# A change to a kernel

A Trainium2 kernel in raw Bass. Each change is traced through the code before it is run; then its result is given, and at the end why.

## The inputs

From the reference program:

~~~python
kernel_name = 'mk_seq_postln_d1_jaxref_r8_02c4b4'
_drawn_inputs = setup_inputs
def setup_inputs(seed: int=0):
    np.random.seed(seed)
    _w = jnp.asarray
    def _L0_attn_setup():
        import jax, jax.numpy as jnp
        import numpy as np
        DIM = 128
        HEADS = 16
        DIM_HEAD = DIM // HEADS
        LATENT = DIM // 4
        SCALE = DIM_HEAD ** (-0.5)
        key = jax.random.key(seed)
        ks = jax.random.split(key, 8)
        B, S = (2, 256)
        init = lambda k, shape, fan_in: jax.random.normal(k, shape, jnp.float32) * fan_in ** (-0.5)
        return {'x': jax.random.normal(ks[0], (B, S, DIM), jnp.float32), 'Wq': init(ks[1], (DIM, DIM), DIM), 'bq': jnp.zeros((DIM,), jnp.float32), 'Wl': init(ks[2], (DIM, LATENT), DIM), 'bl': jnp.zeros((LATENT,), jnp.float32), 'Wk': init(ks[3], (LATENT, DIM), LATENT), 'bk': jnp.zeros((DIM,), jnp.float32), 'Wv': init(ks[4], (LATENT, DIM), LATENT), 'bv': jnp.zeros((DIM,), jnp.float32), 'Wo': init(ks[5], (DIM, DIM), DIM), 'bo': jnp.zeros((DIM,), jnp.float32)}
    _L0_attn_in = _L0_attn_setup()
    def _L0_ffn_setup():
        import jax, jax.numpy as jnp
        import numpy as np
        B, L, H, E, FF, C = (4, 256, 128, 8, 512, 2)
        key = jax.random.key(seed)
        ks = jax.random.split(key, 6)
        s = 0.02
        return {'x': jax.random.normal(ks[0], (B, L, H), dtype=jnp.float32), 'Wg': jax.random.normal(ks[1], (H, E), dtype=jnp.float32) * s, 'W1': jax.random.normal(ks[2], (E, H, FF), dtype=jnp.float32) * s, 'b1': jnp.zeros((E, FF), dtype=jnp.float32), 'W2': jax.random.normal(ks[3], (E, FF, H), dtype=jnp.float32) * s, 'b2': jnp.zeros((E, H), dtype=jnp.float32)}
    _L0_ffn_in = _L0_ffn_setup()
    _d = {'L0_attn_x': _L0_attn_in['x'], 'L0_attn_Wq': _L0_attn_in['Wq'], 'L0_attn_bq': _L0_attn_in['bq'], 'L0_attn_Wl': _L0_attn_in['Wl'], 'L0_attn_bl': _L0_attn_in['bl'], 'L0_attn_Wk': _L0_attn_in['Wk'], 'L0_attn_bk': _L0_attn_in['bk'], 'L0_attn_Wv': _L0_attn_in['Wv'], 'L0_attn_bv': _L0_attn_in['bv'], 'L0_attn_Wo': _L0_attn_in['Wo'], 'L0_attn_bo': _L0_attn_in['bo'], 'L0_ffn_Wg': _L0_ffn_in['Wg'], 'L0_ffn_W1': _L0_ffn_in['W1'], 'L0_ffn_b1': _L0_ffn_in['b1'], 'L0_ffn_W2': _L0_ffn_in['W2'], 'L0_ffn_b2': _L0_ffn_in['b2']}
    _x0 = _d['L0_attn_x']
    _d['L0_attn_x'] = jax.random.normal(jax.random.fold_in(jax.random.key(seed), 1), (16, 256, 128), dtype=_x0.dtype)
    del _x0
    return _d
def setup_inputs(seed=0):
    import zlib
    import numpy as np
    out = dict(_drawn_inputs(seed))
    spreads = {'L0_attn_bq': (0.0, 0.436),
     'L0_attn_bl': (0.0, 0.1),
     'L0_attn_bk': (0.0, 0.8),
     'L0_attn_bv': (0.0, 0.1),
     'L0_attn_bo': (0.0, 0.1),
     'L0_ffn_b1': (0.0, 0.427),
     'L0_ffn_b2': (0.0, 0.1)}
    factors = {}
    for name, (base, spread) in spreads.items():
        noise = np.random.default_rng([zlib.crc32(name.encode()), seed]).standard_normal(out[name].shape)
        drawn = base * np.exp(spread * noise) if base else spread * noise
        out[name] = jnp.asarray(drawn.astype(out[name].dtype))
    for name, factor in factors.items():
        out[name] = (out[name] * factor).astype(out[name].dtype)
    return out
~~~

## The kernel

This version passes the check below. Parts that the changes do not touch are left out, as marked.

~~~python
from contextlib import ExitStack
import concourse.bass as bass
from concourse import mybir
P = 128
ALU = mybir.AluOpType
ACT = mybir.ActivationFunctionType
AX = mybir.AxisListType.X
F32 = mybir.dt.float32
F32R = mybir.dt.float32r
BF16 = mybir.dt.bfloat16
F16 = mybir.dt.float16
I32 = mybir.dt.int32
U32 = mybir.dt.uint32
BATCHES, SEQ, D = 16, 256, 128
HEADS, DH, LATENT = 16, 8, 32
EXPERTS, FF = 8, 512
TOKENS = BATCHES * SEQ
CAPACITY = TOKENS * 2 // EXPERTS
TILES = TOKENS // P
PAIRS = BATCHES // 2
NPART = TILES * EXPERTS
SCALE = DH ** -0.5
EPS = 1e-5
NR = NG = 4
# ... lines 25 to 31 stand in the diff
HOT_PARTS = [TILES // tiles for tiles in HOT_TILES]
EARLY_TURN = (1, 6)
BLOCKS = [[(0, 2)], [(2, 4), (6, 2)]]
TURN_CHUNK = 3
ID_BASE = TOKENS // 2
LAG = 12
T_COLS, LANES = 4, 4
# ... lines 39 to 52 stand in the diff
        at.setdefault(step, []).append((job, 0))
# ... lines 54 to 60 stand in the diff
    for n in range(1, PAIRS):
        for job, step in PREP_STEP.items():
            at.setdefault(32 * (n - 1) + step, []).append((job, n))
        for side in range(2):
# ... lines 65 to 69 left out
        bank = BANK[job[0]]
# ... lines 71 to 75 left out
def due(step, offset):
    b, rest = divmod(step - offset, HEADS)
    return b if rest == 0 and 0 <= b < BATCHES else None
# ... lines 79 to 81 left out
    def next(self):
        self.value += 1
        return self.value
def passed(engine, waits):
    engine.sem_inc(waits, 1)
def post_ln_layer(nc, x, Wq, bq, Wl, bl, Wk, bk, Wv, bv, Wo, bo, Wg, W1, b1, W2, b2, out):
    with ExitStack() as ctx:
        def sb(name, shape, dt=F32):
            return ctx.enter_context(nc.sbuf_tensor(name, shape, dt))
        def psum(name, shape):
            return ctx.enter_context(nc.psum_tensor(name, shape, F32))
        def sem(name):
            return ctx.enter_context(nc.semaphore(name))
# ... lines 95 to 98 left out
        ps_second = banks[:, 5:7]
        ps_pv = banks[:, 7].rearrange("p (r i) -> p r i", r=2)
        ps_up, ps_turn = banks[:, 0:4], banks[:, 4]
        ps_a = ps_job[:, 0]
# ... lines 103 to 109 stand in the diff
        wlk, wlv = sb("wlk", [P, P]), sb("wlv", [P, GATED])
        wo, wg, woT = sb("wo", [P, GATED]), sb("wg", [P, EXPERTS]), sb("woT", [P, P])
        bl_col, bias_in_cols, bias_cols = sb("bl_col", [LATENT, 1]), sb("bias_in_cols", [P, 4]), sb("bias_cols", [P, 2])
# ... lines 113 to 115 left out
        b1_rows, b1_cols = sb("b1_rows", [EXPERTS * FBLK, P]), sb("b1_cols", [P, EXPERTS * FBLK])
        b2_all = sb("b2_all", [P, EXPERTS, D])
        rows = sb("rows", [P, TILES, GATED])
        xT = sb("xT", [P, 2 * SEQ])
        kq_full = sb("kq_full", [P, 2, 2 * SEQ])
        k_full, q_full = kq_full[:, 0], kq_full[:, 1]
        k_hi, k_lo = sb("k_hi", [P, 2 * SEQ], F32R), sb("k_lo", [P, 2 * SEQ], F32R)
# ... lines 123 to 127 left out
        k_pad = sb("k_pad", [P, 2, LANES, T_COLS, 2 * SEQ], F32R)
# ... lines 129 to 134 left out
        o_nat, oT = sb("o_nat", [P, 2, D]), sb("oT", [P, SEQ])
        stats, mv_all = sb("stats", [P, 2, 6]), sb("mv_all", [P, TILES, 2])
        var_eps, rstd = sb("var_eps", [P, 2]), sb("rstd", [P, TILES])
        neg_lg, inverse = sb("neg_lg", [P, 2 * EXPERTS]), sb("inverse", [P, 2 * EXPERTS])
        k_flat = k_pad[:, 0].rearrange("p c t j -> p (c t j)")
        wq_in, wl_in, kv_in, bias_in, out_in, late_in = (
            sem(name) for name in ("wq_in", "wl_in", "kv_in", "bias_in", "out_in", "late_in"))
        x_in = [sem(f"x_in{i}") for i in range(2)]
        ident_made, consts_set, zeroed = sem("ident_made"), sem("consts_set"), sem("zeroed")
        centring_made, gate_made, gate_kept = sem("centring_made"), sem("gate_made"), sem("gate_kept")
        keys_zeroed = [[sem(f"keys_zeroed{i}{c}") for c in range(LANES)] for i in range(2)]
# ... lines 146 to 150 left out
        wlT_copied, wlk_copied, wlv_copied, biases_copied = (
            sem(name) for name in ("wlT_copied", "wlk_copied", "wlv_copied", "biases_copied"))
# ... lines 153 to 161 stand in the diff
        stack_k_in = [[sem(f"stack_k_in{i}{c}") for c in range(LANES)] for i in range(2)]
        shift_in = [sem(f"shift_in{c}") for c in range(LANES)]
        first_full, first_free = sem("first_full"), sem("first_free")
# ... lines 165 to 167 left out
        pool_waits, act_waits = sem("pool_waits"), sem("act_waits")
        indices_set, linked_step = sem("indices_set"), sem("linked_step")
        y_added, var_made, rstd_made, rows_made, lg_made = (
            sem(name) for name in ("y_added", "var_made", "rstd_made", "rows_made", "lg_made"))
        neg_made, powered, plus_made, gates_made, rows_stored = (
# ... lines 173 to 180 stand in the diff
        above, n_above = sb("above", [P, 3]), sb("n_above", [P, 1])
        lo_hi, bounds = sb("lo_hi", [P, 2, EXPERTS]), sb("bounds", [P, 2, EXPERTS])
        hi_col = sb("hi_col", [P, 1])
        part_i, col_i = sb("part_i", [P, 2], I32), sb("col_i", [P, 2, P], I32)
        part_f = sb("part_f", [P, 2])
# ... lines 186 to 197 stand in the diff
        token_i, token_id = sb("token_i", [P, TILES], I32), sb("token_id", [P, TILES])
        def by_group(flat):
# ... lines 200 to 209 left out
        w1_buf = sb("w1_buf", [P, 2, FF])
# ... lines 211 to 214 left out
        w1_hi, w1_lo = (k_flat[:, 1024 * i:1024 * (i + 1)].rearrange("p (s f) -> p s f", s=2)
                        for i in range(2))
# ... lines 217 to 221 left out
        tensor_step, vector_step = sem("tensor_step"), sem("vector_step")
# ... lines 223 to 225 left out
        w1_in, w2_in = ([sem(f"{name}{i}") for i in range(2)] for name in ("w1_in", "w2_in"))
        w1_hi_made, w1_cut, taken_hi_made = sem("w1_hi_made"), sem("w1_cut"), sem("taken_hi_made")
# ... lines 228 to 246 left out
        def copied_out(engine, job):
            engine.wait_ge(job_free[BANK[job[0]]], NUMBER[job] + 1)
# ... lines 249 to 253 left out
        def q_rows(term):
            return slice(32 * term, 32 * term + 32)
        def k_rows(term, c):
# ... lines 257 to 271 stand in the diff
                sp.dma_start(rows[:, 4 * pair:4 * pair + 4, 0:D], x_tiled[:, 4 * pair:4 * pair + 4]
                             ).then_inc(x_in[pair % 2], 16)
            load_x(0)
            sp.dma_start(wq_nat[:], Wq).then_inc(wq_in, 16)
            for i, row in enumerate((bq, bk)):
                for half in range(2):
# ... lines 278 to 284 stand in the diff
                for term in (0, 1):
                    sp.dma_start(q_stack[q_rows(term), 0, side].bitcast(F32), q_hi[:, cols].bitcast(F32)
                                 ).then_inc(first_q_in[side], 16)
                sp.wait_ge(first_q_cut, side + 1)
                sp.dma_start(q_stack[q_rows(2), 0, side].bitcast(F32), q_lo[:, cols].bitcast(F32)
                             ).then_inc(first_q_in[side], 16)
# ... lines 291 to 303 stand in the diff
                sp.dma_start(q_stack[ROWS_1 + c:ROWS_1 + c + 1, b // 2 % 2, b % 2].bitcast(F32),
                             shift_t[:, c].bitcast(F32)).then_inc(shift_in[c], 16)
            def stack_q(pair, side):
                if pair > 1:
                    sp.wait_ge(second_full, 32 * (pair - 1))
# ... lines 309 to 330 left out
            for g in range(LANES * BATCHES):
                pair, ago = divmod(g, 2 * LANES)
# ... lines 333 to 340 stand in the diff
                    elif ago >= 4:
# ... lines 342 to 380 left out
        def _(pool):
# ... lines 382 to 386 left out
            def zero_keys(i, c):
                for t in range(T_COLS):
                    ins = g.memset(k_pad[:, i, c, t].bitcast(F32), 0.0)
                ins.then_inc(keys_zeroed[i][c], 1)
            for c in (1, 3):
                zero_keys(0, c)
# ... lines 393 to 401 stand in the diff
                for side in range(2):
                    for j in range(2):
                        ins = g.memset(v_ones[:, i, side, j], 0.0)
            ins.then_inc(zeroed, 1)
# ... lines 406 to 440 left out
            def split(pair, job, full, hi, lo_, rounded, cut):
                copied_out(pool, (job, pair))
                if job == "q":
                    for sem_in in first_q_in if pair == 1 else stack_q_in[(pair - 1) % 2]:
# ... lines 445 to 451 stand in the diff
                pool.wait_ge(rounded, pair)
                g.tensor_tensor(lo_[:], full, hi[:].bitcast(F32), ALU.subtract).then_inc(cut, 1)
            def normalise_rows(b):
                these = rows[:, 2 * b:2 * b + 2, D:GATED]
# ... lines 456 to 464 left out
                g.tensor_scalar(neg_lg[:], lg[:, 2 * b:2 * b + 2].rearrange("p t e -> p (t e)"), -1.0, 80.0,
                                ALU.mult, ALU.min).then_inc(neg_made, 1)
                for i in range(2):
                    tile = 2 * b + i
# ... lines 469 to 478 stand in the diff
            g.iota(col_i[:, 0], pattern=[[0, 16], [1, EXPERTS]], base=0, channel_multiplier=0).then_inc(indices_set, 1)
            g.iota(col_i[:, 1], pattern=[[1, 16], [0, EXPERTS]], base=0, channel_multiplier=0).then_inc(indices_set, 1)
            g.iota(iota32_i[:], pattern=[[1, 32]], base=0, channel_multiplier=0).then_inc(indices_set, 1)
            g.iota(token_i[:], pattern=[[P, TILES]], base=-ID_BASE, channel_multiplier=1).then_inc(indices_set, 1)
            g.memset(ones_b[:], 1.0).then_inc(indices_set, 1)
# ... lines 484 to 490 stand in the diff
                if pair > 1:
                    normalise_rows(2 * pair - 4)
                copy_v(pair)
                if pair > 1:
# ... lines 495 to 500 stand in the diff
                ids = token_id[:, ts].unsqueeze(2).unsqueeze(3).to_broadcast([P, HOT_TILES[0], GROUPS[0][1], 32])
                g.tensor_tensor(hot_b[0][:, ts], hot_b[0][:, ts], ids, ALU.mult).then_inc(hot_id_made[0], 1)
            pool.wait_ge(found, 1)
            pool.wait_ge(rows_stored, 32 * BATCHES)
# ... lines 505 to 547 left out
        def _(act):
            s = nc.scalar
# ... lines 550 to 559 stand in the diff
                for half in range(2):
                    ins = s.copy(out.rearrange("p (s u d t) -> p s u d t", s=2, u=2, t=T_COLS)[:, half],
                                 nat.rearrange("p (s t u d) -> p s u d t", s=2, t=T_COLS, u=2)[:, half])
                ins.then_inc(done, 1)
# ... lines 564 to 566 left out
            s.copy(xT[:, 0:SEQ], ps_first[:, 0, 0:SEQ]).then_inc(xT_copied[0], 1)
            act.wait_ge(kv_in, 48)
            permute(wkv[:, 0], wk_nat[:], wk_turned)
            def first_hi(side, full, hi, bank, col, done):
# ... lines 571 to 586 stand in the diff
                if kind not in ("max", "woT", "xT", "q", "k", "v", "oT"):
# ... lines 588 to 641 left out
            for part in range(HOT_PARTS[1]):
                act.wait_ge(hot_b_made, HOT_PARTS[0] + part + 1)
                for t in range(part * HOT_TILES[1], (part + 1) * HOT_TILES[1]):
# ... lines 645 to 651 stand in the diff
                    if f == 0 and not (type(n) is int and blk < 2):
                        act.wait_ge(down_full, 4 * n + blk - 1)
                    passed(act, act_waits)
# ... lines 655 to 680 left out
        def _(pe):
# ... lines 682 to 711 left out
            def run_job(job):
# ... lines 713 to 719 left out
                elif kind == "woT":
                    mm = t_.transpose(bank[:, 0:P], wo[:, 0:D], ident)
                elif kind == "wowg":
                    copied_out(pe, ("woT", 0))
                    mm = t_.matmul(bank[:, 0:EXPERTS], woT[:], ident_gate[:, D:GATED], start=True, stop=True)
                elif kind == "bo":
# ... lines 726 to 731 stand in the diff
                        mm = t_.transpose(bank[:, a * P:(a + 1) * P], rows[:, 4 * i + a, 0:D], ident)
                elif kind in ("q", "k"):
                    copied_out(pe, ("xT", i))
                    mm = t_.matmul(bank, wq[:] if kind == "q" else wlk[:], xT[:], start=True, stop=True)
# ... lines 736 to 761 left out
            def first_pass(h):
                b, k = divmod(h, HEADS)
                c, t = divmod(k, T_COLS)
                n, side = divmod(b, 2)
# ... lines 766 to 773 stand in the diff
                    if t == 0 and side == 0:
                        pe.wait_ge(stack_k_in[n % 2][c], loads_before(n))
# ... lines 776 to 820 left out
            for step in range(LAST_STEP + 1):
# ... lines 822 to 825 left out
                if 0 <= step - LAG < STEPS:
                    second_pass(step - LAG)
                for j in range(2):
# ... lines 829 to 846 stand in the diff
            pe.wait_ge(vector_step, stepped.next())
# ... lines 848 to 871 stand in the diff
                if not (type(n) is int and n == 0 and blk == 0):
                    pe.wait_ge(turned_copied, 4 * n + blk)
                for c in range(4):
                    mm = t_.transpose(ps_turn[:, c * P:(c + 1) * P], taken[:, side, 4 * hb + c, 0:D], ident)
# ... lines 876 to 948 left out
        def _(dve):
            v = nc.vector
            for c in (0, 2):
                for t in range(T_COLS):
                    ins = v.memset(k_pad[:, 0, c, t].bitcast(F32), 0.0)
                ins.then_inc(keys_zeroed[0][c], 1)
            dve.wait_ge(wl_turned, 1)
            v.tensor_copy(wlT[:], ps_job[0:LATENT, 1, 0:P]).then_inc(wlT_copied, 1)
            dve.wait_ge(x_turned, 2)
# ... lines 958 to 964 stand in the diff
            def first_lo(side, bank, hi, lo_, hi_made, col, done):
                cols = slice(side * SEQ, (side + 1) * SEQ)
                dve.wait_ge(hi_made, side + 1)
                v.scalar_tensor_tensor(out=lo_[:, cols], in0=bank[:, 0:SEQ], scalar=col, in1=hi[:, cols].bitcast(F32),
                                       op0=ALU.add, op1=ALU.subtract).then_inc(done, 1)
# ... lines 970 to 977 stand in the diff
            v.tensor_copy(wlv[:, D:GATED], ps_pv[:, 1, 0:EXPERTS])
            v.tensor_copy(ident_gate[:, D:GATED], ps_pv[:, 1, 0:EXPERTS]).then_inc(gate_kept, 1)
            v.memset(index[:, EXPERTS:], 0)
            def take_maxima(h):
# ... lines 982 to 986 left out
                v.tensor_reduce(row_max[:, c, 2 * t:2 * t + 2], ps_first[:, h % 3].rearrange("p (i j) -> p i j", i=2),
                                AX, ALU.max).then_inc(first_free, 1)
            def normalised(bank):
                return bank.rearrange("p (g m) -> p g m", m=32)[:, :, 0:2 * (DH + 1)].rearrange(
                    "p g (u m) -> p g u m", u=2)
# ... lines 992 to 1001 stand in the diff
                elif kind == "norm":
                    v.reciprocal(den[:], normalised(bank)[:, :, :, DH]).then_inc(den_done, 1)
# ... lines 1004 to 1016 left out
            def take_stats(b):
                copied_out(dve, ("y", b))
                for i in range(2):
                    v.bn_stats(stats[:, i], rows[:, 2 * b + i, 0:D]).then_inc(stats_done, 1)
            def average(b):
# ... lines 1022 to 1027 stand in the diff
                    n = step - 16
                    for j in range(4):
# ... lines 1030 to 1046 left out
                elif step == 39:
                    dve.wait_ge(linked_step, linked.next())
                    v.tensor_copy(same_eb[:], same_e[:]).then_inc(linked_step, 1)
                elif step == 40:
                    dve.wait_ge(linked_step, linked.next())
                    v.scalar_tensor_tensor(out=before_b[:], in0=col_i[:, 1], scalar=part_f[:, 1:2], in1=same_e[:],
# ... lines 1053 to 1058 stand in the diff
                if step < STEPS:
                    take_maxima(step)
                if due(step, TAIL_STEP["norm"]) is not None:
                    scale_o(due(step, TAIL_STEP["norm"]))
                if due(step, STATS_STEP) is not None:
# ... lines 1064 to 1104 stand in the diff
                dve.wait_ge(linked_step, linked.next())
                v.scalar_tensor_tensor(out=thr[:], in0=widths[:, n, 1:2].to_broadcast([P, 4]), scalar=n_above[:, 0:1],
                                       in1=next_thr[:], op0=ALU.mult, op1=ALU.add).then_inc(linked_step, 1)
                dve.wait_ge(linked_step, linked.next())
# ... lines 1109 to 1112 left out
            dve.wait_ge(linked_step, linked.next())
            v.tensor_scalar(lo_hi[:, 1], ident[:, 0:EXPERTS], hi_col[:, 0:1], None, ALU.mult).then_inc(vector_step, 1)
            dve.wait_ge(vector_step, sent.next())
            dve.wait_ge(tensor_step, read.next())
# ... lines 1117 to 1154 stand in the diff
                v.tensor_scalar(slot_a[group][:], these, 5, None, ALU.arith_shift_right).then_inc(linked_step, 1)
                dve.wait_ge(linked_step, linked.next())
                v.tensor_scalar(slot_b[group][:], these, 31, None, ALU.bitwise_and).then_inc(linked_step, 1)
                dve.wait_ge(linked_step, linked.next())
# ... lines 1159 to 1242 left out
            def two_experts(n, begin, last=False):
                for blk in range(4):
                    if not begin or blk > 1:
                        copy_turned(n, blk)
                    if blk > 1:
                        add_up(n, blk - 2)
# ... lines 1249 to 1254 stand in the diff
            two_experts(0, True)
            with dve.Fori(1, EXPERTS // 2 - 1) as n:
# ... lines 1257 to 1273 left out
def kernel(**inputs):
# ... lines 1275 to 1280 left out
    for name in _INS:
        a = _np.ascontiguousarray(inputs[name])
        arrays[f"in_{name}"] = a
        args.append(nc.dram_tensor(f"in_{name}", a.shape, _mybir.dt.from_np(a.dtype), kind="ExternalInput").ap())
# ... lines 1285 to 1287 left out
~~~

## The check

Each version is built for the chip and then run in the instruction-level simulator with its race detector on. The run must end, and the outputs must be finite and agree with the reference within bounds. A version can fail by a data race, a semaphore race, a deadlock, NaN or inf, wrong values, a read of memory that it has not written, or a refusal by the build. The simulator fills memory that was never written with NaN and refuses most reads of bytes that still belong to an earlier tile.

## Change 1, to the kernel above

~~~diff
--- before.py
+++ after.py
@@ -25,7 +25,7 @@
 TERMS = 3
 GATED = D + EXPERTS
 CHUNKS = CAPACITY // P
-SEARCH_STEPS = 12
+SEARCH_STEPS = 13
 FBLK = FF // P
 GROUPS = [(0, 2), (2, 6)]
 HOT_TILES = [16, 4]
@@ -39,14 +39,15 @@
 STEPS = BATCHES * HEADS
 ROWS_1 = TERMS * 32
 K_TERMS, Q_TERMS = ("hi", "lo", "hi"), ("hi", "hi", "lo")
-BANK = {"max": 0, "woT": 0, "wowg": 0, "bo": 0, "xT": 1, "q": 1, "k": 1, "v": 1, "norm": 1, "oT": 1, "y": 1}
-ONCE_STEP = {"woT": 3, "wowg": 7, "bo": 11}
+BANK = {"max": 0, "woT": 0, "wowg": 0, "bo": 0, "bound": 1, "b1": 1, "xT": 1, "q": 1, "k": 1, "v": 1, "norm": 1, "oT": 1, "y": 1}
+ONCE_STEP = {"woT": 3, "wowg": 7, "bo": 11, "bound": 60, "b1": 220}
 PREP_STEP = {"xT": 4, "q": 10, "k": 12}
 V_STEP = (14, 16)
 TAIL_STEP = {"norm": 34, "oT": 38, "y": 40}
 STATS_STEP, AVERAGE_STEP = 42, 43
-PV_STEP, O_STEP, POWER_STEP = (LAG + 4, LAG + 6), 31, 56
+PV_STEP, O_STEP, POWER_STEP, GATE_STEP = (LAG + 5, LAG + 7), 32, 56, 62
 LAST_STEP = (BATCHES - 1) * HEADS + AVERAGE_STEP
+LATE_GATES = {1: BATCHES - 2, 4: BATCHES - 1}
 def schedule():
     at = {}
     for job, step in ONCE_STEP.items():
@@ -54,7 +55,7 @@
     for side in range(2):
         at.setdefault(2 * side, []).append(("v", side))
     for g in range(LANES * BATCHES):
-        at.setdefault(4 * g + 5, []).append(("max", g))
+        at.setdefault(4 * g + 6, []).append(("max", g))
     for b in range(BATCHES):
         for job, step in TAIL_STEP.items():
             at.setdefault(16 * b + step, []).append((job, b))
@@ -103,7 +104,7 @@
         ident_gate, ones = sb("ident_gate", [P, GATED]), sb("ones", [P, P])
         ident, centring = ident_gate[:, 0:P], sb("centring", [P, P])
         warm = sb("warm", [P, 1])
-        eps_pair, minus_half, minus_one = (sb(name, [P, 2 * EXPERTS]) for name in ("eps_pair", "minus_half", "minus_one"))
+        eps_pair, minus_half = (sb(name, [P, 2 * EXPERTS]) for name in ("eps_pair", "minus_half"))
         wq_nat, wq = sb("wq_nat", [P, P]), sb("wq", [P, P])
         wl, wlT = sb("wl", [P, LATENT]), sb("wlT", [LATENT, P])
         wk_nat, wkv = sb("wk_nat", [LATENT, P]), sb("wkv", [LATENT, 2, P])
@@ -153,9 +154,10 @@
         first_q, first_k, first_q_hi, first_k_hi, first_q_cut, first_k_cut = (
             sem(name) for name in ("first_q", "first_k", "first_q_hi", "first_k_hi", "first_q_cut", "first_k_cut"))
         first_q_in = [sem(f"first_q_in{side}") for side in range(2)]
-        first_k_in = [[sem(f"first_k_in{side}{c}") for c in range(LANES)] for side in range(2)]
+        first_k_in = [[sem(f"first_k_in{c}{side}") if c == 0 or side else None for side in range(2)] for c in range(LANES)]
+        bias_out_in = sem("bias_out_in")
         job_full, job_free = [sem(f"job_full{i}") for i in range(2)], [sem(f"job_free{i}") for i in range(2)]
-        b1_out = sem("b1_out")
+        squared, norm_inverted, bound_made = sem("squared"), sem("norm_inverted"), sem("bound_made")
         rows_biased, logits_biased = sem("rows_biased"), sem("logits_biased")
         q_rounded, k_rounded, q_cut, k_cut = sem("q_rounded"), sem("k_rounded"), sem("q_cut"), sem("k_cut")
         stack_q_in = [[sem(f"stack_q_in{i}{side}") for side in range(2)] for i in range(2)]
@@ -173,8 +175,8 @@
             sem(name) for name in ("neg_made", "powered", "plus_made", "gates_made", "rows_stored"))
         lg = sb("lg", [P, TILES, EXPERTS])
         lgT = sb("lgT", [P, 2 * P])
-        abs_col, abs_row, bound = sb("abs_col", [P, 1]), sb("abs_row", [1, 1]), sb("bound", [1, 1])
-        bound_col = sb("bound_col", [P, 1])
+        gate_square, norm_col = sb("gate_square", [P, P]), sb("norm_col", [P, 1])
+        inverse_norm, bound_col = sb("inverse_norm", [P, 1]), sb("bound_col", [P, 1])
         quarters, widths = sb("quarters", [P, SEARCH_STEPS + 1, 4]), sb("widths", [P, SEARCH_STEPS + 1, 4])
         thr, next_thr = sb("thr", [P, 4]), sb("next_thr", [P, 4])
         counts = sb("counts", [P, 3], BF16)
@@ -186,12 +188,10 @@
         same_e, same_eb = sb("same_e", [P, P]), sb("same_eb", [P, P], BF16)
         before_b = sb("before_b", [P, P], BF16)
         upper_b, ones_b = sb("upper_b", [P, P], BF16), sb("ones_b", [P, P], BF16)
-        gt, ge = sb("gt", [P, TILES, EXPERTS], BF16), sb("ge", [P, TILES, EXPERTS], BF16)
-        tie, sel = sb("tie", [P, TILES, EXPERTS], BF16), sb("sel", [P, TILES, EXPERTS], BF16)
-        gt_sum, gt_all = sb("gt_sum", [P, EXPERTS], BF16), sb("gt_all", [P, EXPERTS])
-        tile_sum = sb("tile_sum", [P, 2, 2], BF16)
-        rank = sb("rank", [P, TILES, EXPERTS])
-        off_slot, slot = sb("off_slot", [P, NPART]), sb("slot", [P, NPART], I32)
+        masks, ge = sb("masks", [P, 2, TILES, EXPERTS], BF16), sb("ge", [P, TILES, EXPERTS], BF16)
+        gt, tie = masks[:, 0], masks[:, 1]
+        tile_sum = sb("tile_sum", [P, 4], BF16)
+        off_slot, slot = sb("off_slot", [P, 2, NPART]), sb("slot", [P, NPART], I32)
         slot_a, slot_b = ([sb(f"{name}{g}", [P, TILES, n], I32) for g, (_, n) in enumerate(GROUPS)]
                           for name in ("slot_a", "slot_b"))
         iota32_i, iota32 = sb("iota32_i", [P, 32], I32), sb("iota32", [P, 32])
@@ -257,15 +257,13 @@
             return slice(32 * term + DH * c, 32 * term + DH * c + DH)
         def loads_before(pair):
             return 16 * TERMS * ((pair + 1) // 2)
-        def first_lane(queue, side, c):
-            cols, lane = slice(side * SEQ, (side + 1) * SEQ), slice(32 * c, 32 * c + 32)
-            queue.wait_ge(first_k_hi, side + 1)
-            for term in (0, 2):
-                queue.dma_start(k_pad[k_rows(term, c), 0, c, :, cols].bitcast(F32), k_hi[lane, cols].bitcast(F32)
-                                ).then_inc(first_k_in[side][c], 16)
-            queue.wait_ge(first_k_cut, side + 1)
-            queue.dma_start(k_pad[k_rows(1, c), 0, c, :, cols].bitcast(F32), k_lo[lane, cols].bitcast(F32)
-                            ).then_inc(first_k_in[side][c], 16)
+        def first_lane(queue, side, c, terms=(0, 2, 1)):
+            cols, lane = slice(0 if c else side * SEQ, (side + 1) * SEQ), slice(32 * c, 32 * c + 32)
+            for term in terms:
+                queue.wait_ge(first_k_cut if term == 1 else first_k_hi, side + 1)
+                queue.dma_start(k_pad[k_rows(term, c), 0, c, :, cols].bitcast(F32),
+                                (k_lo if term == 1 else k_hi)[lane, cols].bitcast(F32)
+                                ).then_inc(first_k_in[c][side], 16)
         @block.sync
         def _(sp):
             def load_x(pair):
@@ -278,7 +276,10 @@
                     sp.dma_start(bias_in_cols[64 * half:64 * half + 64, i:i + 1],
                                  row[64 * half:64 * half + 64].rearrange("(t u d) -> u d t", t=T_COLS, u=2).unsqueeze(3), allow_slow_non_contiguous=True
                                  ).then_inc(bias_in, 16)
-            load_x(1)
+            sp.dma_start(wg[:], Wg).then_inc(out_in, 16)
+            for i, row in ((2, bv), (3, bo)):
+                sp.dma_start(bias_in_cols[:, i:i + 1], row.unsqueeze(1)).then_inc(bias_out_in, 16)
+            sp.dma_start(wo[:, 0:D], Wo).then_inc(out_in, 16)
             def first_q_rows(side):
                 cols = slice(side * SEQ, (side + 1) * SEQ)
                 sp.wait_ge(first_q_hi, side + 1)
@@ -291,13 +292,15 @@
             def load_minus(i, c):
                 sp.dma_start(k_pad[ROWS_1 + c:ROWS_1 + c + 1, i, c].bitcast(F32), minus[:]).then_inc(minus_in[i][c], 16)
             first_q_rows(0)
-            for c in (1, 3):
-                sp.wait_ge(keys_zeroed[0][c], 1)
-                first_lane(sp, 0, c)
+            sp.wait_ge(keys_zeroed[0][0], 1)
+            first_lane(sp, 0, 0, (2, 1))
+            load_x(1)
             sp.wait_ge(minus_made, 1)
             for c in range(LANES):
                 sp.wait_ge(keys_zeroed[0][c], 1)
                 load_minus(0, c)
+            for c in (1, 3):
+                first_lane(sp, 1, c)
             def load_shift(g):
                 b, c = divmod(g, LANES)
                 copied_out(sp, ("max", g))
@@ -333,8 +336,8 @@
                 load_shift(g)
                 if g == 0:
                     first_q_rows(1)
-                elif g <= LANES:
-                    first_lane(sp, 1, g - 1)
+                elif g == 1:
+                    first_lane(sp, 1, 0)
                 if pair + 1 < PAIRS:
                     if ago == 3:
                         stack_q(pair + 1, 0)
@@ -393,9 +396,9 @@
             g.memset(minus[:], -1.0).then_inc(minus_made, 1)
             g.memset(ones[:], 1.0)
             g.memset(eps_pair[:], EPS)
-            g.memset(minus_half[:], -0.5)
-            g.memset(minus_one[:], -1.0).then_inc(consts_set, 1)
-            pool.wait_ge(first_full, 1)
+            g.memset(minus_half[:], -0.5).then_inc(consts_set, 1)
+            pool.wait_ge(ident_made, 1)
+            g.tensor_scalar(centring[:], ident, 1.0 / D, None, ALU.subtract).then_inc(centring_made, 1)
             for c in range(LANES):
                 zero_keys(1, c)
             for i in range(2):
@@ -445,7 +448,7 @@
                         pool.wait_ge(sem_in, loads_before(max(pair - 1, 1)))
                 else:
                     for c in range(LANES):
-                        for sem_in in [first_k_in[i][c] for i in range(2)] if pair == 1 else [stack_k_in[(pair - 1) % 2][c]]:
+                        for sem_in in first_k_in[c][1 if c else 0:] if pair == 1 else [stack_k_in[(pair - 1) % 2][c]]:
                             pool.wait_ge(sem_in, loads_before(max(pair - 1, 1)))
                 passed(pool, pool_waits)
                 g.tensor_copy(hi[:], full).then_inc(rounded, 1)
@@ -469,10 +472,9 @@
                     g.tensor_scalar(rows[:, tile, 0:D], rows[:, tile, 0:D], mv_all[:, tile, 0:1], rstd[:, tile:tile + 1],
                                     ALU.subtract, ALU.mult).then_inc(rows_made, 1)
                 pool.wait_ge(powered, b + 1)
+                if b:
+                    pool.wait_ge(gates_made, b)
                 g.tensor_scalar(inverse[:], neg_lg[:], 1.0, None, ALU.add).then_inc(plus_made, 1)
-                pool.wait_ge(plus_made, b + 1)
-                g.tensor_tensor(these, inverse[:].rearrange("p (t e) -> p t e", t=2),
-                                minus_one[:].rearrange("p (t e) -> p t e", t=2), ALU.pow).then_inc(gates_made, 1)
             copy_v(0)
             add_bo(0)
             g.iota(part_i[:], pattern=[[0, 2]], base=0, channel_multiplier=1).then_inc(indices_set, 1)
@@ -484,7 +486,14 @@
             pool.wait_ge(indices_set, 6)
             g.affine_select(out=upper_b[:], in_=ones_b[:], compare_op=ALU.is_gt, fill=0.0, base=0,
                             pattern=[[1, P]], channel_multiplier=-1).then_inc(indices_set, 1)
+            def take_bound():
+                copied_out(pool, ("bound", 0))
+                g.tensor_tensor(inverse_norm[:], norm_col[:], minus_half[:, 0:1], ALU.pow).then_inc(norm_inverted, 1)
+                pool.wait_ge(norm_inverted, 1)
+                g.tensor_tensor(bound_col[:], norm_col[:], inverse_norm[:], ALU.mult).then_inc(bound_made, 1)
             for pair in range(1, PAIRS):
+                if pair == 3:
+                    take_bound()
                 add_bo(pair)
                 split(pair, "q", q_full, q_hi, q_lo, q_rounded, q_cut)
                 split(pair, "k", k_full, k_hi, k_lo, k_rounded, k_cut)
@@ -495,6 +504,10 @@
                     normalise_rows(2 * pair - 3)
             for b in range(BATCHES - 4, BATCHES):
                 normalise_rows(b)
+            pool.wait_ge(w1_in[0], 16)
+            pool.wait_ge(w1_hi_made, 1)
+            passed(pool, pool_waits)
+            g.tensor_tensor(w1_lo[:, 0], w1_buf[:, 0], w1_hi[:, 0].bitcast(F32), ALU.subtract).then_inc(w1_cut, 1)
             for part in range(HOT_PARTS[0]):
                 ts = slice(part * HOT_TILES[0], (part + 1) * HOT_TILES[0])
                 pool.wait_ge(hot_b_made, part + 1)
@@ -550,10 +563,6 @@
             act.dma_start(wl[:], Wl).then_inc(wl_in, 16)
             for dst, src in ((wk_nat[:], Wk), (wkv[:, 1], Wv), (bl_col[:], bl.unsqueeze(1))):
                 act.dma_start(dst, src).then_inc(kv_in, 16)
-            act.dma_start(wg[:], Wg).then_inc(out_in, 16)
-            for i, row in ((2, bv), (3, bo)):
-                act.dma_start(bias_in_cols[:, i:i + 1], row.unsqueeze(1)).then_inc(bias_in, 16)
-            act.dma_start(wo[:, 0:D], Wo).then_inc(out_in, 16)
             act.wait_ge(ident_made, 1)
             s.activation(warm[:], ident[:, 0:1], ACT.Exp).then_inc(warmed, 1)
             def permute(out, nat, done):
@@ -571,16 +580,16 @@
                 act.wait_ge(full, side + 1)
                 s.activation(hi[:, side * SEQ:(side + 1) * SEQ], bank[:, 0:SEQ], ACT.Identity,
                              bias=col).then_inc(done, 1)
-            act.wait_ge(bias_in, 96)
+            act.wait_ge(bias_in, 64)
             first_hi(0, first_q, q_hi, ps_first[:, 1], bq_col, first_q_hi)
             act.wait_ge(biases_copied, 1)
             first_hi(0, first_k, k_hi, ps_first[:, 2], bk_col, first_k_hi)
             act.wait_ge(keys_zeroed[0][0], 1)
-            first_lane(act, 0, 0)
+            first_lane(act, 0, 0, (0,))
             first_hi(1, first_q, q_hi, ps_second[:, 0], bq_col, first_q_hi)
             first_hi(1, first_k, k_hi, ps_second[:, 1], bk_col, first_k_hi)
             act.wait_ge(keys_zeroed[0][2], 1)
-            first_lane(act, 0, 2)
+            first_lane(act, 1, 2)
             def evacuate(job):
                 kind, i = job
                 bank = ps_job[:, BANK[kind]]
@@ -645,7 +654,7 @@
                     flat = hot_b[1][:, t].rearrange("p e s -> p (e s)")
                     ins = s.activation(flat, flat, ACT.Copy, scale=token_id[:, t:t + 1])
                 ins.then_inc(hot_id_made[1], 1)
-            act.wait_ge(b1_out, 1)
+            copied_out(act, ("b1", 0))
             def gelu(n, blk):
                 for f in range(FBLK):
                     act.wait_ge(up_full, 16 * n + 4 * blk + f + 1)
@@ -726,6 +735,12 @@
                     copied_out(pe, ("wowg", 0))
                     t_.matmul(bank[:, 0:GATED], bv_col.to_broadcast([P, P]), wo[:], start=True, stop=False)
                     mm = t_.matmul(bank[:, 0:GATED], bo_col.to_broadcast([P, P]), ident_gate[:], start=False, stop=True)
+                elif kind == "bound":
+                    pe.wait_ge(squared, 1)
+                    mm = t_.matmul(bank[:, 0:1], gate_square[:], ones[:, 0:1], start=True, stop=True)
+                elif kind == "b1":
+                    pe.wait_ge(late_in, 32)
+                    mm = t_.transpose(bank[:, 0:EXPERTS * FBLK], b1_rows[:], ident[0:EXPERTS * FBLK, 0:EXPERTS * FBLK])
                 elif kind == "xT":
                     pe.wait_ge(x_in[i % 2], 16 * (i // 2 + 1))
                     for a in range(4):
@@ -766,8 +781,8 @@
                 if n == 0:
                     if k == 0:
                         pe.wait_ge(first_q_in[side], 16 * TERMS)
-                    if t == 0:
-                        pe.wait_ge(first_k_in[side][c], 16 * TERMS)
+                    if t == 0 and (side == 0 or c == 0):
+                        pe.wait_ge(first_k_in[c][0 if side == 0 and c == 0 else 1], 16 * TERMS)
                 else:
                     if k == 0:
                         pe.wait_ge(stack_q_in[n % 2][side], loads_before(n))
@@ -829,18 +844,11 @@
                     if step >= PV_STEP[j] and (step - PV_STEP[j]) % 4 == 0 and (step - PV_STEP[j]) // 4 < LANES * BATCHES:
                         pv((step - PV_STEP[j]) // 4, j)
             stepped = Count()
-            pe.wait_ge(late_in, 32)
-            t_.transpose(ps_second[:, 0, 0:EXPERTS * FBLK], b1_rows[:],
-                         ident[0:EXPERTS * FBLK, 0:EXPERTS * FBLK]).then_inc(tensor_step, 1)
             pe.wait_ge(lg_made, BATCHES)
             for i in range(2):
                 mm = t_.transpose(ps_a[:, i * P:(i + 1) * P], lg[:, 16 * i:16 * i + 16].rearrange("p t e -> p (t e)"),
                                   ident)
             mm.then_inc(tensor_step, 1)
-            pe.wait_ge(vector_step, stepped.next())
-            t_.transpose(ps_pv[0:1, 0, 0:P], abs_col[:], ident).then_inc(tensor_step, 1)
-            pe.wait_ge(vector_step, stepped.next())
-            t_.matmul(ps_a[:, 0:1], ones[0:1, :], bound[:], start=True, stop=True).then_inc(tensor_step, 1)
             for n in range(SEARCH_STEPS):
                 pe.wait_ge(counted, 3 * n + 3)
                 t_.matmul(ps_pv[:, 0, 0:3], same_eb[:], counts[:], start=True, stop=True).then_inc(totalled, 1)
@@ -848,24 +856,20 @@
             t_.matmul(ps_a[:, 0:2 * EXPERTS], ones[:], lo_hi[:].rearrange("p a e -> p (a e)"), start=True,
                       stop=True).then_inc(tensor_step, 1)
             pe.wait_ge(vector_step, stepped.next())
-            t_.matmul(ps_pv[:, 0, 0:EXPERTS], ones_b[:], gt_sum[:], start=True, stop=True).then_inc(tensor_step, 1)
-            def prefix(mask, which):
-                flat = mask[:].rearrange("p t e -> p (t e)")
-                for i in range(2):
-                    mm = t_.matmul(ps_pv[:, 1, i:i + 1], flat[:, i * P:(i + 1) * P], ones_b[:, 0:1], start=True, stop=True)
-                mm.then_inc(tensor_step, 1)
-                pe.wait_ge(vector_step, stepped.next())
-                t_.matmul(ps_a[:, 0:NPART], upper_b[:], flat, start=True, stop=False, skip_group_check=True)
-                first = tile_sum[:, which, 0:1].to_broadcast([P, P])
-                second = tile_sum[:, which, 1:2].to_broadcast([P, P])
-                t_.matmul(ps_a[:, 0:P], first, before_b[:], start=False, stop=False, skip_group_check=True)
-                t_.matmul(ps_a[:, P:2 * P], first, same_eb[:], start=False, stop=False, skip_group_check=True)
-                t_.matmul(ps_a[:, P:2 * P], second, before_b[:], start=False, stop=True,
-                          skip_group_check=True).then_inc(tensor_step, 1)
+            masks_flat = masks[:].rearrange("p w t e -> p (w t e)")
+            for i in range(4):
+                mm = t_.matmul(ps_pv[:, 1, i:i + 1], masks_flat[:, i * P:(i + 1) * P], ones_b[:, 0:1], start=True, stop=True)
+            mm.then_inc(tensor_step, 1)
             pe.wait_ge(vector_step, stepped.next())
-            prefix(tie, 0)
-            pe.wait_ge(vector_step, stepped.next())
-            prefix(sel, 1)
+            t_.matmul(ps_a, upper_b[:], masks_flat, start=True, stop=False, skip_group_check=True)
+            SUMS = {0: [(0, before_b)], 1: [(0, same_eb), (1, before_b)],
+                    2: [(0, same_eb), (1, same_eb), (2, before_b)],
+                    3: [(0, same_eb), (1, same_eb), (2, same_eb), (3, before_b)]}
+            for half, terms in SUMS.items():
+                for i, ends in terms:
+                    mm = t_.matmul(ps_a[:, half * P:(half + 1) * P], tile_sum[:, i:i + 1].to_broadcast([P, P]), ends[:],
+                                   start=False, stop=(half == 3 and i == 3), skip_group_check=True)
+            mm.then_inc(tensor_step, 1)
             def turn(n, blk):
                 side, hb = divmod(blk, 2)
                 pe.wait_ge(taken_in[blk], 64 * (n + 1))
@@ -958,7 +962,8 @@
             v.tensor_copy(xT[:, SEQ:], ps_job[:, 0, 0:SEQ]).then_inc(xT_copied[1], 1)
             dve.wait_ge(weights_made, 1)
             v.tensor_copy(wlk[:], ps_job[:, 1, 0:P]).then_inc(wlk_copied, 1)
-            dve.wait_ge(bias_in, 96)
+            dve.wait_ge(bias_in, 64)
+            dve.wait_ge(bias_out_in, 32)
             dve.wait_ge(biases_made, 1)
             v.tensor_tensor(bias_cols[:], ps_pv[:, 0, 0:2], bias_in_cols[:, 1:3], ALU.add).then_inc(biases_copied, 1)
             dve.wait_ge(biases_copied, 1)
@@ -970,8 +975,6 @@
             first_lo(0, ps_first[:, 1], q_hi, q_lo, first_q_hi, bq_col, first_q_cut)
             first_lo(0, ps_first[:, 2], k_hi, k_lo, first_k_hi, bk_col, first_k_cut)
             v.tensor_copy(wlv[:, 0:D], ps_job[:, 1, P:2 * P]).then_inc(wlv_copied, 1)
-            dve.wait_ge(ident_made, 1)
-            v.tensor_scalar(centring[:], ident, 1.0 / D, None, ALU.subtract).then_inc(centring_made, 1)
             first_lo(1, ps_second[:, 0], q_hi, q_lo, first_q_hi, bq_col, first_q_cut)
             first_lo(1, ps_second[:, 1], k_hi, k_lo, first_k_hi, bk_col, first_k_cut)
             dve.wait_ge(gate_made, 1)
@@ -992,10 +995,14 @@
             def evacuate(job):
                 kind, b = job
                 bank = ps_job[:, BANK[kind]]
-                if kind not in ("wowg", "bo", "norm", "y"):
+                if kind not in ("wowg", "bo", "bound", "b1", "norm", "y"):
                     return
                 made(dve, job)
-                if kind == "wowg":
+                if kind == "bound":
+                    ins = v.tensor_scalar(norm_col[:], bank[:, 0:1], 1.002 * D, 2.0 ** -100, ALU.mult, ALU.max)
+                elif kind == "b1":
+                    ins = v.tensor_copy(b1_cols[:], bank[:, 0:EXPERTS * FBLK])
+                elif kind == "wowg":
                     ins = v.tensor_copy(wo[:, D:GATED], bank[:, 0:EXPERTS])
                 elif kind == "bo":
                     ins = v.tensor_copy(bo_all[:], bank[:, 0:GATED])
@@ -1022,6 +1029,10 @@
                 dve.wait_ge(stats_done, 2 * b + 2)
                 for i in range(2):
                     v.bn_aggr(mv_all[:, 2 * b + i], stats[:, i]).then_inc(mv_done, 1)
+            def gate_rows(b):
+                dve.wait_ge(plus_made, b + 1)
+                v.reciprocal(rows[:, 2 * b:2 * b + 2, D:GATED], inverse[:].rearrange("p (t e) -> p t e", t=2)
+                             ).then_inc(gates_made, 1)
             sent, linked = Count(), Count()
             def routing_constant(step):
                 if 16 <= step < 16 + SEARCH_STEPS + 1:
@@ -1053,6 +1064,24 @@
                                            op0=ALU.is_gt, op1=ALU.mult).then_inc(linked_step, 1)
                 elif step == 41:
                     dve.wait_ge(linked_step, linked.next())
+                    spread = ident_gate[:, D:GATED].unsqueeze(1).to_broadcast([P, P // EXPERTS, EXPERTS])
+                    v.tensor_tensor(gate_square[:].rearrange("p (t e) -> p t e", e=EXPERTS), spread, spread, ALU.mult
+                                    ).then_inc(squared, 1)
+                elif step == 90:
+                    dve.wait_ge(bound_made, 1)
+                    v.tensor_scalar(bound_col[:].bitcast(I32), bound_col[:].bitcast(I32), 0x7F800000, None,
+                                    ALU.bitwise_and).then_inc(linked_step, 1)
+                elif step == 92:
+                    dve.wait_ge(linked_step, linked.next())
+                    v.tensor_scalar(bound_col[:], bound_col[:], 2.0, None, ALU.mult).then_inc(linked_step, 1)
+                elif step == 94:
+                    dve.wait_ge(linked_step, linked.next())
+                    v.tensor_scalar(widths[:], quarters[:], bound_col[:, 0:1], None, ALU.mult).then_inc(linked_step, 1)
+                elif step == 96:
+                    dve.wait_ge(linked_step, linked.next())
+                    v.tensor_scalar(thr[:], widths[:, 0], bound_col[:, 0:1], None, ALU.subtract).then_inc(linked_step, 1)
+                elif step == 98:
+                    dve.wait_ge(linked_step, linked.next())
             for step in range(LAST_STEP + 1):
                 for job in JOBS_AT.get(step, ()):
                     evacuate(job)
@@ -1064,41 +1093,25 @@
                     take_stats(due(step, STATS_STEP))
                 if due(step, AVERAGE_STEP) is not None:
                     average(due(step, AVERAGE_STEP))
+                if due(step, GATE_STEP) is not None:
+                    gate_rows(due(step, GATE_STEP))
                 routing_constant(step)
             def cut_w1(n, side):
                 dve.wait_ge(w1_in[side], 16 * (n + 1))
                 dve.wait_ge(w1_hi_made, 2 * n + side + 1)
                 v.tensor_tensor(w1_lo[:, side], w1_buf[:, side], w1_hi[:, side].bitcast(F32),
                                 ALU.subtract).then_inc(w1_cut, 1)
-            cut_w1(0, 0)
             read = Count()
             dve.wait_ge(tensor_step, read.next())
-            v.tensor_copy(b1_cols[:], ps_second[:, 0, 0:EXPERTS * FBLK]).then_inc(b1_out, 1)
-            dve.wait_ge(tensor_step, read.next())
             v.tensor_copy(lgT[:], ps_a[:, 0:2 * P]).then_inc(linked_step, 1)
-            dve.wait_ge(linked_step, linked.next())
-            v.tensor_reduce(abs_col[:], lgT[:], AX, ALU.max, apply_absolute_value=True).then_inc(vector_step, 1)
-            dve.wait_ge(vector_step, sent.next())
-            dve.wait_ge(tensor_step, read.next())
-            v.tensor_reduce(abs_row[:], ps_pv[0:1, 0, 0:P], AX, ALU.max).then_inc(linked_step, 1)
-            dve.wait_ge(linked_step, linked.next())
-            v.tensor_scalar(bound[:].bitcast(I32), abs_row[:].bitcast(I32), 0x7F800000, None,
-                            ALU.bitwise_and).then_inc(linked_step, 1)
-            dve.wait_ge(linked_step, linked.next())
-            v.tensor_scalar(bound[:], bound[:], 2.0, 2.0 ** -100, ALU.mult, ALU.max).then_inc(vector_step, 1)
-            dve.wait_ge(vector_step, sent.next())
-            dve.wait_ge(tensor_step, read.next())
-            v.tensor_copy(bound_col[:], ps_a[:, 0:1]).then_inc(linked_step, 1)
-            dve.wait_ge(linked_step, linked.next())
-            v.tensor_scalar(widths[:], quarters[:], bound_col[:, 0:1], None, ALU.mult).then_inc(linked_step, 1)
-            dve.wait_ge(linked_step, linked.next())
-            v.tensor_scalar(thr[:], widths[:, 0], bound_col[:, 0:1], None, ALU.subtract).then_inc(linked_step, 1)
             dve.wait_ge(linked_step, linked.next())
             for n in range(SEARCH_STEPS):
                 for j in range(3):
                     v.tensor_scalar(hits[:, j], lgT[:], thr[:, j + 1:j + 2], None, ALU.is_ge, ALU.add,
                                     accum_out=counts[:, j:j + 1]).then_inc(counted, 1)
                 v.tensor_scalar(next_thr[:], widths[:, n + 1], thr[:, 0:1], None, ALU.add)
+                if n in LATE_GATES:
+                    gate_rows(LATE_GATES[n])
                 dve.wait_ge(totalled, n + 1)
                 v.tensor_scalar(above[:], ps_pv[:, 0, 0:3], CAPACITY - 0.5, None, ALU.is_ge, ALU.add,
                                 accum_out=n_above[:]).then_inc(linked_step, 1)
@@ -1117,38 +1130,23 @@
             v.tensor_copy(bounds[:].rearrange("p a e -> p (a e)"), ps_a[:, 0:2 * EXPERTS]).then_inc(linked_step, 1)
             dve.wait_ge(linked_step, linked.next())
             wide = [P, TILES, EXPERTS]
-            v.tensor_tensor(gt[:], lg[:], bounds[:, 1].unsqueeze(1).to_broadcast(wide), ALU.is_ge).then_inc(linked_step, 1)
+            v.tensor_tensor(gt, lg[:], bounds[:, 1].unsqueeze(1).to_broadcast(wide), ALU.is_ge).then_inc(linked_step, 1)
             dve.wait_ge(linked_step, linked.next())
-            with nc.allow_low_precision("counts up to 32 are exact in bfloat16"):
-                v.tensor_reduce(gt_sum[:], gt[:].rearrange("p t e -> p e t"), AX, ALU.add).then_inc(vector_step, 1)
-                dve.wait_ge(vector_step, sent.next())
             v.tensor_tensor(ge[:], lg[:], bounds[:, 0].unsqueeze(1).to_broadcast(wide), ALU.is_ge).then_inc(linked_step, 1)
             dve.wait_ge(linked_step, linked.next())
-            dve.wait_ge(tensor_step, read.next())
-            v.tensor_copy(gt_all[:], ps_pv[:, 0, 0:EXPERTS]).then_inc(linked_step, 1)
-            dve.wait_ge(linked_step, linked.next())
-            v.tensor_tensor(tie[:], ge[:], gt[:], ALU.subtract).then_inc(vector_step, 1)
+            v.tensor_tensor(tie, ge[:], gt, ALU.subtract).then_inc(vector_step, 1)
             dve.wait_ge(vector_step, sent.next())
             dve.wait_ge(tensor_step, read.next())
-            v.tensor_copy(tile_sum[:, 0], ps_pv[:, 1, 0:2]).then_inc(vector_step, 1)
+            v.tensor_copy(tile_sum[:], ps_pv[:, 1, 0:4]).then_inc(vector_step, 1)
             dve.wait_ge(vector_step, sent.next())
             dve.wait_ge(tensor_step, read.next())
-            ranks = ps_a[:, 0:NPART].rearrange("p (t e) -> p t e", e=EXPERTS)
-            v.tensor_tensor(rank[:], ranks, gt_all[:].unsqueeze(1).to_broadcast(wide), ALU.add).then_inc(linked_step, 1)
-            dve.wait_ge(linked_step, linked.next())
-            v.scalar_tensor_tensor(out=ge[:], in0=rank[:], scalar=CAPACITY - 0.5, in1=tie[:],
-                                   op0=ALU.is_lt, op1=ALU.mult).then_inc(linked_step, 1)
-            dve.wait_ge(linked_step, linked.next())
-            v.tensor_tensor(sel[:], gt[:], ge[:], ALU.add).then_inc(vector_step, 1)
-            dve.wait_ge(vector_step, sent.next())
-            v.tensor_scalar(off_slot[:], sel[:].rearrange("p t e -> p (t e)"), float(TOKENS), -float(TOKENS),
-                            ALU.mult, ALU.add).then_inc(linked_step, 1)
-            dve.wait_ge(linked_step, linked.next())
-            dve.wait_ge(tensor_step, read.next())
-            v.tensor_copy(tile_sum[:, 1], ps_pv[:, 1, 0:2]).then_inc(vector_step, 1)
-            dve.wait_ge(vector_step, sent.next())
-            dve.wait_ge(tensor_step, read.next())
-            v.tensor_tensor(slot[:], ps_a[:, 0:NPART], off_slot[:], ALU.add).then_inc(linked_step, 1)
+            for which in range(2):
+                v.scalar_tensor_tensor(out=off_slot[:, which], in0=ps_a[:, which * NPART:(which + 1) * NPART],
+                                       scalar=-float(TOKENS), in1=masks[:, which].rearrange("p t e -> p (t e)"),
+                                       op0=ALU.add, op1=ALU.mult).then_inc(linked_step, 1)
+                dve.wait_ge(linked_step, linked.next())
+            v.scalar_tensor_tensor(out=slot[:], in0=off_slot[:, 0], scalar=float(TOKENS), in1=off_slot[:, 1],
+                                   op0=ALU.add, op1=ALU.add).then_inc(linked_step, 1)
             dve.wait_ge(linked_step, linked.next())
             for group, (first, n) in enumerate(GROUPS):
                 these = slot[:].rearrange("p (t e) -> p t e", e=EXPERTS)[:, :, first:first + n]
@@ -1249,6 +1247,8 @@
                     elif not begin:
                         add_up(n - 1, blk + 2)
                     if blk == 1:
+                        if begin:
+                            dve.wait_ge(w1_cut, 1)
                         cut_w1(n, 1)
                     elif blk == 3 and not last:
                         cut_w1(n + 1, 0)
~~~

### Trace

1. Hunks in order.
- `SEARCH_STEPS` goes from 12 to 13, which sizes `quarters`, `widths` and the search.
- `BANK` and `ONCE_STEP` gain jobs `bound` (bank 1, step 60) and `b1` (bank 1, step 220). `PV_STEP` and `O_STEP` move one later, `GATE_STEP` 62 and `LATE_GATES` appear, and max jobs move to 4g+6.
- `minus_one` goes. `first_k_in` becomes [lane][side], with side 0 only for lane 0. New semaphores: `bias_out_in`, `squared`, `norm_inverted`, `bound_made`. `b1_out` goes.
- Buffers: `gate_square`, `norm_col`, `inverse_norm`, `masks` (gt and tie), `tile_sum` [P,4], `off_slot` [P,2,256]. `sel`, `rank`, `gt_sum`, `gt_all`, `abs_col`, `abs_row` and `bound` go.
- Sync/Act: `first_lane` takes terms; wg, wo, bv and bo loads move to sync; lanes 1 to 3 load both sides at once.
- Pool: makes `centring`, takes the bound, cuts the first W1 half; the reciprocal of the gates leaves it.
- PE: new jobs, one joint prefix over 512 columns. DVE: `gate_rows`, bound chain at steps 90 to 98, new slot arithmetic.

2. Are the lane loads counted right? Lane 0 side 0: Act issues term 0 and sync issues (2, 1), 3×16 = 48 on `first_k_in[0][0]`. Lane 0 side 1: sync at `g == 1`, 48 on `[0][1]`. Lanes 1 and 3 on sync and lane 2 on Act use side=1, so `slice(0 if c else ...)` gives columns 0 to 512 and 48 on `[c][1]`. PE waits `first_k_in[c][0 if side == 0 and c == 0 else 1]` for 48: step 0 takes [0][0], step 4 takes [1][1], step 16 takes [0][1]. No `None` is reached. Pool's `first_k_in[c][1 if c else 0:]` covers both of lane 0's and the single one of the rest.

3. Can those loads overtake the zeroing? Sync waits `keys_zeroed[0][c]` for all lanes in the minus loop before lanes 1 and 3; Act waits lane 2 before its own. Each term waits `first_k_hi`/`first_k_cut` for side+1 = 2, after both halves. Those increments come from Act's `first_hi(1, ...)`, issued before `first_lane(act, 1, 2)`, and DVE's `first_lo(1, ...)`; neither needs step 4. No cycle.

4. Bias counts: bq and bk in two halves make 4×16 = 64, matching both `wait_ge(bias_in, 64)`. bv and bo make 32 on `bias_out_in`, which DVE takes before `biases_copied`. PE's bo job runs after `copied_out(pe, ("wowg", 0))`, behind that DVE work. PE's early waits are left out.

5. `centring` on Pool: it waits `ident_made` and then increments `centring_made`. DVE's later ident reads lost an explicit wait, yet DVE passes `gate_made`, which PE reaches through the centring product. The removed `first_full` wait guarded when `k_pad[:, 1]` zeroing started; no earlier user of that half is printed.

6. New jobs. Steps 60 and 220: norm falls on 50, 66 and 210, 226; oT on 54, 70 and 214, 230; xT, q, k, v on other steps. Act's `evacuate` returns for both kinds; DVE handles both. `squared` comes at DVE step 41, before PE step 60. `gate_square` column (t, e) holds the squares of expert e's centred gate weights; against `ones[:, 0:1]` it gives the squared norm of those of expert m mod 8 on partition m, the layout of `lgT`. The b1 job waits `late_in` 32 at step 220. Where those loads are issued is left out, so whether they sit behind a step past 220 cannot be settled here.

7. Bound value: sqrt(1.002·128·|g|²) bounds a normalised row's logit. Masking to the exponent and doubling gives a power of two above it. With |g| near 0.23 that is 4; an interval of 8 divided by 4^13 is about 1.2e-7, so the extra search step pays for the looser bound. The bound is equal for all partitions of one expert, and `same_eb` totals stay coherent.

8. Chain order: pool's `take_bound` at pair 3 follows `normalise_rows(1)`, which needs Act at step 72 and `gates_made` 1 from DVE step 62. DVE waits `bound_made` at step 90, so it is not blocked before. Steps 90, 92, 94, 96 increment `linked_step` and 92, 94, 96, 98 consume. `quarters` now ends at step 29; the branches in the left-out lines between it and step 39 are not seen.

9. Gates: `due` gives b = 0 at 62 up to b = 13 at 270; b = 14 would be 286, past `LAST_STEP` 283, hence `LATE_GATES` 14 and 15 at n = 1 and 4. Could b = 15 deadlock? Pool needs `gates_made` 15, which `gate_rows(14)` gives at n = 1. DVE reaches it after the logit transposes, which need `lg_made` 16; Pool uses `lg` for `neg_lg` before that gates wait. DVE's n = 4 wait then finds `plus_made` 16. `inverse` is rewritten only after `gates_made` b. `neg_lg` is rewritten by the same Pool that read it, behind Pool's own waits on `rstd_made` and `lg_made` in between.

10. W1: Pool cuts (0,0) after `w1_in[0]` 16 and `w1_hi_made` 1. DVE waits `w1_cut` 1 before its own (0,1), so `w1_cut` increments are ordered.

11. Step counts in routing. Tensor: logits 1, bounds 2, block sums 3, prefix 4. Vector: `lo_hi` 1, tie 2, `tile_sum` 3. PE's `stepped` takes 1, 2, 3; DVE's `sent` 1, 2, 3 and `read` 1 to 4. They match, and each reuse of `ps_a` follows the DVE read through those waits.

12. Joint prefix: 512 fp32 columns fill one 2 KiB bank. The Trainium skill's PSUM page says a first matmul clears the bank's bits and later ones accumulate where set; start=True covers all 512, then ten products add. Half 1 gets block 0 plus earlier tiles of block 1; halves 2 and 3 add both gt blocks, so ties rank behind all gt. Block sums reach 128, exact in bfloat16.

13. Slots: (rank−4096)·mask, then +4096. A gt or tie entry yields its rank; others yield 4096. The capacity test vanished: do late ties leak? A tie of rank 1024 or more has `slot_a` of 32 or above, and unselected ones 128, outside the 32 positions of `iota32`; rank 1023 gives 31. Each instruction reads one PSUM tensor.

14. Second-pass delay: batch b's last pv is at 16b+31, O at 32, next pv at 33, norm at 34; the order survives. Space: `gate_square` and the second `off_slot` add 1.5 KiB, `rank` and `sel` free 1.5 KiB. Semaphores balance at four in, four out.

15. No fault follows from printed lines. The riskiest new access is the 512-column accumulation into `ps_a`, closed by the start=True product over the whole bank and vector step 3. The unseen issue point of the `late_in` loads is the remaining risk. The version is expected to pass.

Verdict before the run: it passes the check (chance of passing: 82 in 100).

### Result

The version passed the check. It also gave the right result on a Trainium2 chip.

## Why change 1 passed

A near version failed with a data race:

~~~text
RaceCondition: Single-core race (core 0)
READ(ident_gate) without proper synchronization with prior op WRITE(ident_gate) which is Pool instruction #7, but this READ is only synchronized with Pool instructions through #5.
Prior Instruction I-558 :  PL TensorScalarAffineSelect out=[dt.float32@ident_gate_set:[[136, 128], [1, 128]]] in=[R[Pool_val_1065353216_559], dt.float32@ident_gate_set:[[136, 128], [1, 128]]] base=0 pattern=[[-1, 128]] channel_multiplier=1 compare_op=AluOpType.not_equal fill_value=nan  update:S[ident_made]++1
[cut]
~~~

From that version to this one:

~~~diff
--- before.py
+++ after.py
@@ -398,4 +398,5 @@
             g.memset(eps_pair[:], EPS)
             g.memset(minus_half[:], -0.5).then_inc(consts_set, 1)
+            pool.wait_ge(ident_made, 1)
             g.tensor_scalar(centring[:], ident, 1.0 / D, None, ALU.subtract).then_inc(centring_made, 1)
             for c in range(LANES):
~~~

The moved `centring` product is where this could most easily break. `g.tensor_scalar(centring[:], ident, 1.0 / D, None, ALU.subtract)` used to run on the Vector engine behind its own `dve.wait_ge(ident_made, 1)`. It now runs on Pool, the engine whose affine select finishes `ident` and increments `ident_made`. `pool.wait_ge(ident_made, 1)` directly above it orders the read after that write.

The near version differs only by lacking that wait. Its message reports a READ of `ident_gate` against Pool instruction #7, the affine select with `update:S[ident_made]++1`, while the READ is synchronized only through #5. The reading instruction is cut off; it is likely the `centring` product. The deciding rule comes from the message: a Pool read of what an earlier Pool instruction wrote needs a wait or an explicit drain, and issue order on the same queue does not count.

The Trainium skill's GPSIMD page states the hazard for partitions that a different core wrote. Both operands here start at partition 0, so each core reads its own 16 partitions. Whether the near version would go wrong on a chip is not run.

The trace in hindsight. The forecast was right. Step 5 decided it: it names Pool's wait on `ident_made` before `centring`, though step 15 ranks the `ps_a` accumulation as riskier. Recounted and found right: 48 per lane semaphore, 64 and 32 for the biases, gate steps 62 to 270 against `LAST_STEP` 283, four tensor and three vector counts, ten prefix products, and four semaphores in and out. Step 5's route through `gate_made` and the start of zeroing `k_pad[:, 1]`, step 6's issue point of the `late_in` loads, and step 8's steps between 29 and 39 rested on left-out lines. The pass settles these doubts for this version in the simulator, and the right chip result agrees for the run made.

To carry over. When an instruction moves onto the Pool engine that produced its operand, check that a wait that covers the producer, or an explicit drain, stands before it: the race detector does not take Pool issue order as ordering a read after a write.
